# Alternating staging buffers for the last six transposed count pieces between ScalarE and GpSimd

A Trainium2 kernel in raw Bass, reviewed for correctness before it was run.

## The reference

~~~python
import numpy as np
import jax
import jax.numpy as jnp
def _softmax(x, axis=-1):
    return jax.nn.softmax(x, axis=axis)
def _gelu(x):
    return jax.nn.gelu(x, approximate=True)
def _silu(x):
    return jax.nn.silu(x)
def _sigmoid(x):
    return jax.nn.sigmoid(x)
def _layernorm(x, axis=-1, eps=1e-05):
    m = jnp.mean(x, axis=axis, keepdims=True)
    v = jnp.var(x, axis=axis, keepdims=True)
    return (x - m) / jnp.sqrt(v + eps)
def _scatter_add(tgt, idx, src, axis=0):
    return tgt.at[idx].add(src)
def _segment_sum(src, seg, n):
    return jax.ops.segment_sum(src, seg, n)
kernel_name = 'mk_gps_d1_gnn_r8_56791c'
def setup_inputs(seed: int=0):
    np.random.seed(seed)
    _w = jnp.asarray
    def _rec_inputs():
        import jax
        import jax.numpy as jnp
        _gk = jax.random.key(seed)
        x = -0.0002117 + 1 * jax.random.normal(jax.random.fold_in(_gk, 1), (1250, 512), jnp.float32)
        _s = jax.random.randint(jax.random.fold_in(_gk, 2), (10000,), 0, 1250, jnp.int32)
        _d = jax.random.randint(jax.random.fold_in(_gk, 3), (10000,), 0, 1250, jnp.int32)
        _loop = jnp.arange(1250, dtype=jnp.int32)
        src = jnp.concatenate([_s, _d, _loop])
        dst = jnp.concatenate([_d, _s, _loop])
        _o = jnp.argsort(dst, stable=True)
        src = src[_o]
        dst = dst[_o]
        return (x, src, dst)
    x, src, dst = _rec_inputs()
    def _L0_gnn_setup():
        import jax, jax.numpy as jnp
        import numpy as np
        N = 6250
        IN_CH = 512
        OUT_CH = 512
        DEG = 32
        E = N * DEG
        key = jax.random.key(seed)
        kx, kwc, kwn, kb, ke = jax.random.split(key, 5)
        x = jax.random.normal(kx, (N, IN_CH), dtype=jnp.float32)
        bound = 1.0 / np.sqrt(IN_CH)
        wc = jax.random.uniform(kwc, (IN_CH, OUT_CH), minval=-bound, maxval=bound, dtype=jnp.float32)
        wn = jax.random.uniform(kwn, (IN_CH, OUT_CH), minval=-bound, maxval=bound, dtype=jnp.float32)
        bias = jax.random.uniform(kb, (OUT_CH,), minval=-bound, maxval=bound, dtype=jnp.float32)
        src = jnp.repeat(jnp.arange(N, dtype=jnp.int64), DEG)
        dst = jax.random.randint(ke, (E,), 0, N, dtype=jnp.int64)
        edge_index = jnp.stack([src, dst], axis=0)
        return {'x': x, 'wc': wc, 'wn': wn, 'bias': bias, 'edge_index': edge_index}
    _L0_gnn_all = _L0_gnn_setup()
    _L0_gnn_in = {k: v for k, v in _L0_gnn_all.items() if k in ('wc', 'wn', 'bias')}
    del _L0_gnn_all
    def _L0_mix_setup():
        import jax, jax.numpy as jnp
        import numpy as np
        HEADS = 8
        DIM_HEAD = 64
        EPS = 1e-05
        def layer_norm(x, gamma):
            mu = jnp.mean(x, axis=-1, keepdims=True)
            var = jnp.var(x, axis=-1, keepdims=True)
            return (x - mu) * jax.lax.rsqrt(var + EPS) * gamma
        key = jax.random.key(seed)
        k1, k2, k3 = jax.random.split(key, 3)
        b, n, dim = (4, 2048, 512)
        hidden = HEADS * DIM_HEAD
        x = jax.random.normal(k1, (b, n, dim), dtype=jnp.float32)
        norm_gamma = jnp.ones((dim,), dtype=jnp.float32)
        w_qkv = jax.random.normal(k2, (hidden * 3, dim), dtype=jnp.float32) * dim ** (-0.5)
        w_out = jax.random.normal(k3, (dim, hidden), dtype=jnp.float32) * hidden ** (-0.5)
        out_gamma = jnp.ones((dim,), dtype=jnp.float32)
        return {'x': x, 'norm_gamma': norm_gamma, 'w_qkv': w_qkv, 'w_out': w_out, 'out_gamma': out_gamma}
    _L0_mix_all = _L0_mix_setup()
    _L0_mix_in = {k: v for k, v in _L0_mix_all.items() if k in ('norm_gamma', 'w_qkv', 'w_out', 'out_gamma')}
    del _L0_mix_all
    def _L0_ffn_setup():
        import jax, jax.numpy as jnp
        import numpy as np
        DIM = 512
        FFN_DIM = 1408
        GROUP = 128
        EPS = 1e-05
        def _quantize_weight(w, group_size):
            o, i = w.shape
            wg = w.reshape(o, i // group_size, group_size)
            scale = jnp.mean(jnp.abs(wg), axis=-1, keepdims=True) + EPS
            wq = jnp.clip(jnp.round(wg / scale), -1.0, 1.0) * scale
            return wq.reshape(o, i)
        def _bitlinear(x, w, group_size=GROUP):
            wq = w + jax.lax.stop_gradient(_quantize_weight(w, group_size) - w)
            return jnp.einsum('bsd,fd->bsf', x, wq)
        key = jax.random.key(seed)
        k_x, k_g, k_u, k_d = jax.random.split(key, 4)
        x = jax.random.normal(k_x, (8, 512, DIM), dtype=jnp.float32)
        sd_in = 1.0 / np.sqrt(DIM)
        sd_ffn = 1.0 / np.sqrt(FFN_DIM)
        w_gate = jax.random.normal(k_g, (FFN_DIM, DIM), dtype=jnp.float32) * sd_in
        w_up = jax.random.normal(k_u, (FFN_DIM, DIM), dtype=jnp.float32) * sd_in
        w_down = jax.random.normal(k_d, (DIM, FFN_DIM), dtype=jnp.float32) * sd_ffn
        return {'x': x, 'w_gate': w_gate, 'w_up': w_up, 'w_down': w_down}
    _L0_ffn_all = _L0_ffn_setup()
    _L0_ffn_in = {k: v for k, v in _L0_ffn_all.items() if k in ('w_gate', 'w_up', 'w_down')}
    del _L0_ffn_all
    return {'x': x, 'src': src, 'dst': dst, 'L0_gnn_wc': _L0_gnn_in['wc'], 'L0_gnn_wn': _L0_gnn_in['wn'], 'L0_gnn_bias': _L0_gnn_in['bias'], 'L0_mix_norm_gamma': _L0_mix_in['norm_gamma'], 'L0_mix_w_qkv': _L0_mix_in['w_qkv'], 'L0_mix_w_out': _L0_mix_in['w_out'], 'L0_mix_out_gamma': _L0_mix_in['out_gamma'], 'L0_ffn_w_gate': _L0_ffn_in['w_gate'], 'L0_ffn_w_up': _L0_ffn_in['w_up'], 'L0_ffn_w_down': _L0_ffn_in['w_down']}
def reference(x, src, dst, L0_gnn_wc, L0_gnn_wn, L0_gnn_bias, L0_mix_norm_gamma, L0_mix_w_qkv, L0_mix_w_out, L0_mix_out_gamma, L0_ffn_w_gate, L0_ffn_w_up, L0_ffn_w_down):
    import jax
    import jax.numpy as jnp
    def _L0_gnn_ref(x, wc, wn, bias, edge_index):
        import jax, jax.numpy as jnp
        import numpy as np
        N = 6250
        IN_CH = 512
        OUT_CH = 512
        DEG = 32
        E = N * DEG
        alpha = x @ wc
        beta = x @ wn
        src, dst = (edge_index[0], edge_index[1])
        sums = jax.ops.segment_sum(beta[dst], src, num_segments=x.shape[0])
        counts = jax.ops.segment_sum(jnp.ones_like(src, dtype=beta.dtype), src, num_segments=x.shape[0])
        gamma = sums / counts[:, None]
        return alpha + gamma + bias
    def _L0_mix_ref(x, norm_gamma, w_qkv, w_out, out_gamma):
        import jax, jax.numpy as jnp
        import numpy as np
        HEADS = 8
        DIM_HEAD = 64
        EPS = 1e-05
        def layer_norm(x, gamma):
            mu = jnp.mean(x, axis=-1, keepdims=True)
            var = jnp.var(x, axis=-1, keepdims=True)
            return (x - mu) * jax.lax.rsqrt(var + EPS) * gamma
        b, n, dim = x.shape
        h, d = (HEADS, DIM_HEAD)
        scale = d ** (-0.5)
        x = layer_norm(x, norm_gamma)
        qkv = jnp.einsum('bnc,fc->bnf', x, w_qkv)
        q, k, v = jnp.split(qkv, 3, axis=-1)
        to_bhnd = lambda t: t.reshape(b, n, h, d).transpose(0, 2, 1, 3)
        q, k, v = (to_bhnd(q), to_bhnd(k), to_bhnd(v))
        q = jax.nn.softmax(q, axis=-1) * scale
        k = jax.nn.softmax(k, axis=-2)
        context = jnp.einsum('bhnd,bhne->bhde', k, v)
        out = jnp.einsum('bhde,bhnd->bhne', context, q)
        out = out.transpose(0, 2, 1, 3).reshape(b, n, h * d)
        out = jnp.einsum('bnf,cf->bnc', out, w_out)
        return layer_norm(out, out_gamma)
    def _L0_ffn_ref(x, w_gate, w_up, w_down):
        import jax, jax.numpy as jnp
        import numpy as np
        DIM = 512
        FFN_DIM = 1408
        GROUP = 128
        EPS = 1e-05
        def _quantize_weight(w, group_size):
            o, i = w.shape
            wg = w.reshape(o, i // group_size, group_size)
            scale = jnp.mean(jnp.abs(wg), axis=-1, keepdims=True) + EPS
            wq = jnp.clip(jnp.round(wg / scale), -1.0, 1.0) * scale
            return wq.reshape(o, i)
        def _bitlinear(x, w, group_size=GROUP):
            wq = w + jax.lax.stop_gradient(_quantize_weight(w, group_size) - w)
            return jnp.einsum('bsd,fd->bsf', x, wq)
        gate = _bitlinear(x, w_gate)
        up = _bitlinear(x, w_up)
        h = jax.nn.silu(gate) * up
        return _bitlinear(h, w_down)
    edge_index = jnp.stack([src, dst])
    xn = _layernorm(x, axis=-1)
    x = x + _L0_gnn_ref(xn, L0_gnn_wc, L0_gnn_wn, L0_gnn_bias, edge_index) + _L0_mix_ref(xn[None], L0_mix_norm_gamma, L0_mix_w_qkv, L0_mix_w_out, L0_mix_out_gamma)[0]
    x = x + _L0_ffn_ref(_layernorm(x, axis=-1)[None], L0_ffn_w_gate, L0_ffn_w_up, L0_ffn_w_down)[0]
    return x
_drawn_inputs = setup_inputs
def setup_inputs(seed=0):
    import zlib
    import numpy as np
    out = dict(_drawn_inputs(seed))
    spreads = {'L0_mix_norm_gamma': (1.0, 0.2), 'L0_mix_out_gamma': (1.0, 0.2)}
    factors = {'L0_gnn_bias': 3.627}
    for name, (base, spread) in spreads.items():
        noise = np.random.default_rng([zlib.crc32(name.encode()), seed]).standard_normal(out[name].shape)
        drawn = base * np.exp(spread * noise) if base else spread * noise
        out[name] = jnp.asarray(drawn.astype(out[name].dtype))
    for name, factor in factors.items():
        out[name] = (out[name] * factor).astype(out[name].dtype)
    return out
~~~

## The kernel before

This version passed the check below.

Parts that the change does not touch are left out, as marked.

~~~python
from contextlib import ExitStack
import concourse.bass as bass
from concourse import mybir
F32 = mybir.dt.float32
F16 = mybir.dt.float16
I32 = mybir.dt.int32
F8 = mybir.dt.float8e4
ALU = mybir.AluOpType
ACT = mybir.ActivationFunctionType
AX = mybir.AxisListType
EPS = 1e-5
W_SCALE = 64.0
X_SCALE = 32.0
Q_SCALE = 64.0
C_SCALE = 256.0
H_SCALE = 16.0
HEAD = 64
PARTS = ((0, 0), (1, 0), (0, 1))
def gps_layer(nc, x, src, dst, wc, wn, bias, g_norm, w_qkv, w_out, g_out, w_gate, w_up, w_down, out):
    N, D = x.shape
    E, = src.shape
    F = w_gate.shape[0]
    P = 125
    NT = N // P
    NCH = E // P
    ROWS = NCH // 2
    SPAN = 50
    NB = N // SPAN
    PAIR = 2 * P // SPAN
    PIECES = 6
    AT_PREP = 5
    POOL_GROUPS = 10
    AHEAD = 5
    MOST = 8
    GRP = 4
    K = D // 128
    FT = F // 128
    HEADS = D // HEAD
    NC3 = [(0, 417), (417, 417), (834, 416)]
    TILES_OF = [-(-(a + n) // P) for a, n in NC3]
    MIX = 1.0 / (Q_SCALE * C_SCALE * HEAD ** 0.5)
    UNDO = 1.0 / (W_SCALE * X_SCALE)
    assert N == NT * P and E == 2 * ROWS * P and D == 512 and w_qkv.shape[0] == 3 * D and F == FT * 128
    assert ROWS <= 128 and SPAN * NT <= 512 and 2 * P % SPAN == 0
    with ExitStack() as ctx:
        def sb(name, shape, dt):
            return ctx.enter_context(nc.sbuf_tensor(name, shape, dt))
        def sem(name):
            return ctx.enter_context(nc.semaphore(name))
        bank = [ctx.enter_context(nc.psum_tensor(f"bank{i}", [128, 512], F32)) for i in range(8)]
# ... lines 51 to 53 left out
        iota_lane = sb("iota_lane", [P, 128], F16)
        block_at = sb("block_at", [ROWS, NB], F32)
        chunk_up = sb("chunk_up", [ROWS, 2], F32)
        chunk_dn = sb("chunk_dn", [ROWS, 2], F32)
# ... lines 58 to 78 left out
        ext = sb("ext", [ROWS, 2, 2], F32)
        bounds = sb("bounds", [NB, 3], F32)
        brow = sb("brow", [1, 2 * NB + 1], I32)
        gsum = sb("gsum", [128, 2, 12], F32)
        gthr = sb("gthr", [128, 2, 3, 12], F32)
# ... lines 84 to 90 left out
        def view(at, shape, dt, zone=zone):
# ... lines 92 to 99 left out
            if len(shape) > 2:
                v = v.rearrange(f"p ({' '.join(names)}) -> p {' '.join(names)}", **{c: s for c, s in zip(names, shape[1:])})
            return v
        AT_OUT, AT_CN, AT_QKV, AT_KV = 9376, 11424, 15520, 21664
        counts = view(0, [P, NT, N], F16)
        counts_lo = view(6250, [P, NT, N], F8)
        woutT = view(AT_OUT, [128, 2, K, D], F16)
        wcn = view(AT_CN, [128, 2, K, 2 * D], F16)
# ... lines 108 to 114 left out
        oh_lane = [view(2054, [P, MOST, 126], F16, small), oh_lane1]
        stage_c = view(AT_KV + 9120, [P, NT * SPAN], F32)
        stage_t = view(AT_KV + 9620, [P, 4 * P], F32)
        e_lane = view(AT_KV + 10120, [P, NCH + MOST], F32)
        e_key = view(1876, [P, NCH + MOST], F32, small)
        cs_hi = [view(0, [P, NT, 2 * P], F16, small), view(AT_OUT, [P, NT, 2 * P], F16)]
        cs_lo = [view(1250, [P, NT, 2 * P], F8, small), view(AT_OUT + 1250, [P, NT, 2 * P], F8)]
        edges_i = view(0, [ROWS, 2, 2 * P], I32, small)
        edges = view(500, [ROWS, 2, 2, P], F32, small)
        ov = view(1000, [ROWS, 2, 4, NB], F32, small)
        tile_of = view(1200, [ROWS, 2, 2 * P], F32, small)
        qe, qn = xn[:, 0, :], xn[:, 1, :]
        ering = view(0, [P, 2, D], F32, small)
        kmax = view(2040, [P, D], F32, small)
        w2 = view(AT_CN, [128, 2, K, D], F16)
        ctxn = view(AT_CN + 2048, [128, 2, 128], F32)
        ctxT = view(AT_CN + 2304, [128, 2, 2, 128], F16)
        xn2 = view(0, [P, 2, D], F32, small)
        sg = view(1024, [128, 2, 417], F32, small)
        hf = view(1860, [128, 2, 417], F32, small)
        wraw = view(AT_QKV, [128, 2, 12, 128], F32)
        wa = view(AT_QKV + 3072, [128, 2, 12, 128], F32)
        wb_first = view(1024, [128, 12, 128], F32, small)
        wb = [view(at, [128, 12, 128], F32) for at in (AT_KV, FT * N)]
        wgu = view(AT_KV + 1536, [128, 2, 2, 2 * K * 128], F16)
        wdT = view(AT_KV + 3584, [128, 2, FT, D], F16)
        hT = view(0, [128, 2, FT, N], F16)
        S = {}
        def sems(text):
            for n in text.split():
                S[n] = sem(n)
        sems("""v_own p_own edge_in small_in gain_in x_in0 x_in1 x_in2 x_in3 x_in4 raw_in0 raw_in1 wr_in0 wr_in1
            g_ident g_const stats_v gcol_d r_ready r2_ready gT_mm
            edge_f edge_k bound_v bT_mm bp_mm brow_d oh_ready ex_ready ex_used cnt_mm cs_out cs_lo t_mm t_out t_lo
            prep_T prep_out prep_lo wcn_own wcn_hi wcn_lo cn_mm crec_d
            xn_ready xT_done xT_hi xT_lo beta_mm k_mm v_mm q_mm alpha_mm
            beta_hi beta_lo k_out kmax_d v_hi v_lo q_max q_sub q_exp q_sum q_rec q_norm qT_mm qT_hi qT_lo
            xb_done acc_done kmT_mm kmc_d kmb_mm k_sub k_exp ek_hi ek_lo v_one ctx_mm ctx_n ctxT_mm
            ctx_zero ctx_hi ctx_lo w2_mm w2_hi w2_lo gam_mm gam_d mix_mm mst_v mst_p mix_n mix_g x1_d x1_st x1_p x2_n
            x2T_mm x2_hi x2_lo wr_abs wr_scale wr_thr wr_a wr_b wr_q wr_T wr_hi wr_lo gu_mm sg_d hf_d h_hi h_lo dn_mm dn_d
            out_0 out_1""")
        def tiles(b):
            return b[:, 0:K * P].rearrange("p (k n) -> p k n", k=K)
        block = ctx.enter_context(nc.Block())
        def hidden(buffer, part, i):
            return buffer[:, part, bass.ds(i, 1), :].rearrange("p o n -> p (o n)")
        def piece(n):
            u0 = n % 3 * 4
            return n // 3, slice(u0 * P, min(u0 + 4, NT) * P)
        def bounds_at(engine, b):
            regs = [engine.alloc_register(f"bound_{b}_{n}") for n in range(2 * AHEAD)]
            engine.reg_load(regs, brow[0:1, 2 * b:2 * (b + AHEAD)])
            return {b + i: (engine.snap(regs[2 * i], min_val=0, max_val=NCH),
                            engine.snap(regs[2 * i + 1], min_val=0, max_val=NCH), regs[2 * i]) for i in range(AHEAD)}
        def pieces_at(b):
            pair, r = b // PAIR - 1, b % PAIR
            n = PIECES * pair
            return [] if pair < 0 else [n, n + 1] if r == 0 else [n + 1 + r]
        p0, w0 = PIECES * (NB // PAIR - 1), 3 * K
        TAIL = ([(0, w0), (0, w0 + 1)],
                [(1, p0), (1, p0 + 1), (0, w0 + 2), (1, p0 + 2), (1, p0 + 3)],
                [(0, w0 + 3), (1, p0 + 4), (1, p0 + 5)])
        def preps_at(b):
            n = b - AT_PREP
            return [n] if 0 <= n < 3 * K else []
        AT_TURN, AT_BIAS, AT_PRODUCT, AT_BETA = -1, 0, 1, 3
        def tile_at(b, first):
            return [t for t in range(NT) if t * 12 // 5 + first == b]
        @block.sync
        def _(sp):
            for a, e in enumerate((src, dst)):
                sp.dma_start(edges_i[:, a, :], e.rearrange("(r e) -> r e", e=2 * P)).then_inc(S["edge_in"], 16)
            sp.dma_start(grow[:], g_norm.rearrange("(k p) -> k p", p=128)).then_inc(S["small_in"], 16)
            sp.dma_start(rows_b[:], bias.rearrange("(a d) -> a d", a=1).broadcast_to([P, D])).then_inc(S["small_in"], 16)
            def load_raw(n):
                if n in (2, 3):
                    sp.wait_ge(S["wcn_lo"], n - 1)
                elif n >= 4:
                    sp.wait_ge(S["prep_T"], 4 * (n - 3))
                w = [wc, wn, w_qkv[0:D, :], w_qkv[D:2 * D, :], w_qkv[2 * D:3 * D, :], w_out][n]
                sp.dma_start(raw[:, n % 2, :, :], w.rearrange("(j p) c -> p j c", p=128)).then_inc(S[f"raw_in{n % 2}"], 16)
            for t in range(0, NT, 2):
                sp.dma_start(xr[:, t:t + 2, :], x[t * P:(t + 2) * P, :].rearrange("(t p) d -> p t d", p=P)).then_inc(S[f"x_in{t // 2}"], 16)
                if t < 4:
                    load_raw(t // 2)
            for n in range(2, 6):
                load_raw(n)
            sp.wait_ge(S["xb_done"], NT)
            sp.dma_start(rows_b[:], g_out.rearrange("(a d) -> a d", a=1).broadcast_to([P, D])).then_inc(S["gain_in"], 16)
            sp.wait_ge(S["v_mm"], NT)
            for i in range(FT):
                if i >= 2:
# ... lines 207 to 216 left out
                sp.dma_start(out[t * P:(t + 1) * P, :], xr[:, t, :]).then_inc(S[f"out_{t % 2}"], 16)
            for h in range(2):
                sp.wait_ge(S[f"out_{h}"], 16 * NT // 2)
        @block.gpsimd
        def _(g):
            n_own = [0]
            def own(ins):
                n_own[0] += 1
                ins.then_inc(S["p_own"], 1)
                g.wait_ge(S["p_own"], n_own[0])
            def iota(out, pattern, base, mult):
                g.iota(out, pattern, base=base, channel_multiplier=mult, allow_small_or_imprecise_dtypes=True).then_inc(S["g_const"], 1)
            iota(block_at[:], [[SPAN, NB]], 0, 0)
            iota(chunk_up[:], [[1, 2]], 1, 2)
            iota(chunk_dn[:], [[-1, 2]], NCH, -2)
            g.memset(ident[:], 0.0).then_inc(S["g_ident"], 1)
            g.wait_ge(S["g_ident"], 1)
            g.affine_select(out=ident[:], in_=ident[:], compare_op=ALU.not_equal, fill=1.0, base=0,
                            pattern=[[-1, 128]], channel_multiplier=1).then_inc(S["g_ident"], 1)
            iota(iota_key[:].rearrange("p (u d) -> p u d", u=NT), [[1, NT], [NT, SPAN]], 0, 0)
            iota(iota_lane[:], [[1, 128]], 0, 0)
            g.memset(e_lane[:, NCH:NCH + MOST], -1.0).then_inc(S["g_const"], 1)
            g.memset(e_key[:, NCH:NCH + MOST], -1.0).then_inc(S["g_const"], 1)
            g.memset(ones_h[:], 1.0).then_inc(S["g_const"], 1)
            g.memset(halfpow[:], -0.5).then_inc(S["g_const"], 1)
            g.wait_ge(S["g_ident"], 2)
            g.tensor_copy(ident_h[:], ident[:]).then_inc(S["g_const"], 1)
            g.wait_ge(S["g_const"], 10)
            def prep_low(n):
                g.wait_ge(S["prep_out"], n + 1)
                to, k = (wqkvT, n % K) if n < 3 * K else (woutT, n % K)
                d = slice((n // K) * D, (n // K + 1) * D) if n < 3 * K else slice(0, D)
                g.tensor_tensor(to[:, 1, k, d], stage_w[:, n % 2, :], to[:, 0, k, d], ALU.subtract).then_inc(S["prep_lo"], 1)
            def span_low(b):
                g.wait_ge(S["cs_out"], b + 1)
                pair, d = b // PAIR % 2, slice(b % PAIR * SPAN, (b % PAIR + 1) * SPAN)
                if b % PAIR == 0 and b >= 2 * PAIR:
                    g.wait_ge(S["t_mm"], PIECES * (b // PAIR - 1))
                g.tensor_tensor(cs_lo[pair][:, :, d], stage_c.rearrange("p (u d) -> p u d", u=NT), cs_hi[pair][:, :, d], ALU.subtract, saturate=False).then_inc(S["cs_lo"], 1)
            def piece_low(n):
                g.wait_ge(S["t_out"], n + 1)
                m, d = piece(n)
                g.tensor_tensor(counts_lo[:, m, d], stage_t[:, 0:d.stop - d.start], counts[:, m, d], ALU.subtract, saturate=False).then_inc(S["t_lo"], 1)
            def x_scales(t0, t1):
                g.wait_ge(S["stats_v"], t1)
                c = slice(t0, t1)
                own(g.tensor_scalar(nvar[:, c], mv[:, c, 1], EPS, None, ALU.add))
                own(g.tensor_tensor(rstd[:, c], nvar[:, c], halfpow[:, c], ALU.pow))
                own(g.tensor_tensor(nmean[:, c], mv[:, c, 0], rstd[:, c], ALU.mult))
                g.tensor_scalar(nmean[:, c], nmean[:, c], -1.0, None, ALU.mult).then_inc(S["r_ready"], 1)
                own(g.tensor_tensor(nvar[:, c], rstd[:, c], rstd[:, c], ALU.mult))
                own(g.tensor_tensor(nvar[:, c], nvar[:, c], mv[:, c, 1], ALU.mult))
                own(g.tensor_scalar(nvar[:, c], nvar[:, c], EPS, None, ALU.add))
                own(g.tensor_tensor(r2k[:, c], nvar[:, c], halfpow[:, c], ALU.pow))
                own(g.tensor_scalar(r2v[:, c], r2k[:, c], X_SCALE * UNDO, None, ALU.mult))
                g.tensor_scalar(r2k[:, c], r2k[:, c], UNDO, None, ALU.mult).then_inc(S["r2_ready"], 1)
            def bias_in(t):
                g.wait_ge(S["xn_ready"], t + 1)
                g.tensor_tensor(xr[:, t, :], xr[:, t, :], rows_b[:], ALU.add).then_inc(S["xb_done"], 1)
            def wcn_low(i):
                g.wait_ge(S["wcn_hi"], i + 1)
                g.tensor_tensor(wcn[:, 1, :, i * D:(i + 1) * D], raw[:, i % 2, :, :], wcn[:, 0, :, i * D:(i + 1) * D], ALU.subtract).then_inc(S["wcn_lo"], 1)
            x_scales(0, 2)
            wcn_low(0)
            g.wait_ge(S["small_in"], 32)
            for b in range(NB):
                if b == 3:
                    x_scales(4, NT)
                if b == 0:
                    wcn_low(1)
                    x_scales(2, 4)
                span_low(b)
                for n in preps_at(b):
                    prep_low(n)
                for n in pieces_at(b):
                    piece_low(n)
                for t in tile_at(b, AT_BIAS):
                    bias_in(t)
            for at in TAIL[0] + TAIL[1] + TAIL[2]:
                (piece_low if at[0] else prep_low)(at[1])
            g.wait_ge(S["cnt_mm"], NB)
            g.wait_ge(S["t_lo"], 3 * NT)
            for h in range(2):
                g.memset(vp[:, h, :, :, 128:129].rearrange("p t k o -> p (t k) o"), 1.0 - h).then_inc(S["v_one"], 1)
            g.wait_ge(S["beta_mm"], NT)
            g.wait_ge(S["alpha_mm"], NT)
            g.memset(ctxT, 0.0).then_inc(S["ctx_zero"], 1)
            for t in range(NT):
                g.wait_ge(S["ek_hi"], t + 1)
                g.tensor_tensor(ek[:, t, 1, :], ering[:, t % 2, :], ek[:, t, 0, :], ALU.subtract).then_inc(S["ek_lo"], 1)
            def mix_stats(t):
                m = mst[:, t % 2, :]
# ... lines 309 to 323 left out
            def quantise_low(i):
# ... lines 325 to 330 left out
                if i == 0:
                    g.wait_ge(S["kmT_mm"], 1)
                low = wb_first if i < 2 else wb[i % 2]
                th = gthr[:, i % 2, :, :]
                for j in range(12 if i < 2 else POOL_GROUPS):
                    ins = g.tensor_scalar(low[:, j, :], wraw[:, i % 2, j, :], th[:, 2, j:j + 1], th[:, 0, j:j + 1], ALU.is_lt, ALU.mult)
                ins.then_inc(S["wr_b"], 1)
                g.wait_ge(S["wr_b"], i + 1)
                g.wait_ge(S["wr_a"], i + 1)
                g.tensor_tensor(wa[:, i % 2, :, :], wa[:, i % 2, :, :], low, ALU.subtract).then_inc(S["wr_q"], 1)
            quantise_low(0)
            quantise_low(1)
# ... lines 343 to 353 left out
        def _(pe):
            def triple(to, stat, mov, pairs, first=True, last=True):
                n, total = 0, 3 * len(pairs)
                for p in pairs:
                    for a, m in PARTS:
                        ins = pe.matmul(to, stat(a, p), mov(m, p), start=first and n == 0, stop=last and n == total - 1)
                        n += 1
                return ins
            def turn_x(t):
                pe.wait_ge(S["xn_ready"], t + 1)
# ... lines 364 to 400 left out
            def count(b):
# ... lines 402 to 409 left out
                with pe.If_ne(more, 0):
                    with pe.Fori(lo + MOST, lo + (extra + MOST), GRP):
                        w = pe.snap(visit, min_val=0, max_val=NB * (NCH + GRP))
                        for q in range(GRP):
                            pe.wait_ge(S["ex_ready"], w + (q + 1))
                            pe.matmul(to, oh_lane[other][:, q, 0:P], oh_key[:, other * MOST + q, :], start=False, stop=True, skip_group_check=True).then_inc(S["ex_used"], 1)
                        pe.reg_add(visit, visit, GRP)
                pe.matmul(bank[b % 2][0:1, 511:512], ones_h[:], ones_h[:], start=False, stop=True, skip_group_check=True).then_inc(S["cnt_mm"], 1)
            bound = {}
            def turn_counts(n):
                m, d = piece(n)
                pair, e = m // 2, slice(m % 2 * P, m % 2 * P + P)
                pe.wait_ge(S["cs_lo"], PAIR * (pair + 1))
                if n >= 2:
                    pe.wait_ge(S["t_out"], n - 1)
                for u in range(d.start // P, d.stop // P):
                    to = bank[2 + n % 2][0:P, u * P - d.start:(u + 1) * P - d.start]
# ... lines 427 to 458 left out
            def turn_q(t):
# ... lines 460 to 462 left out
                else:
                    pe.wait_ge(S["t_out"], 3 * NT)
                for k in range(K):
                    ins = pe.transpose(bank[2][:, k * P:(k + 1) * P], qn[:, k * 128:(k + 1) * 128], ident[0:P, 0:P])
                ins.then_inc(S["qT_mm"], 1)
            pe.wait_ge(S["prep_lo"], 3 * K)
            for t in range(NT):
# ... lines 470 to 478 left out
                if t < 2:
                    pe.wait_ge(S["cs_out"], NB)
                else:
                    pe.wait_ge(S["k_out"], t - 1)
# ... lines 483 to 498 left out
            ins.then_inc(S["kmT_mm"], 1)
            pe.wait_ge(S["t_lo"], 3 * NT)
            pe.wait_ge(S["q_sub"], NT)
            for u in range(NT):
                for m in range(NT):
                    pe.matmul(bank[6][0:P, u:u + 1], counts[:, m, u * P:(u + 1) * P], ones_h[:], start=m == 0, stop=m == NT - 1, skip_group_check=True)
            with pe.If(over):
                for u in range(NT):
                    for m in range(NT):
                        pe.matmul(bank[6][0:P, u:u + 1], counts[:, m, u * P:(u + 1) * P], ones_h[:], start=m == 0, stop=False, skip_group_check=True)
                        pe.matmul(bank[6][0:P, u:u + 1], counts_lo[:, m, u * P:(u + 1) * P], ones_h[:], start=False, stop=m == NT - 1, skip_group_check=True)
            pe.matmul(bank[6][0:1, 511:512], ones_h[:], ones_h[:], start=False, stop=True, skip_group_check=True).then_inc(S["cn_mm"], 1)
            pe.wait_ge(S["kmc_d"], 1)
            for k in range(K):
# ... lines 513 to 515 left out
            def gamma(t):
# ... lines 517 to 519 left out
                for m in range(NT):
                    for c in range(2):
                        if m == NT - 1 and c == 1:
                            with pe.If(over):
                                for o in range(NT):
                                    pe.matmul(to, counts_lo[:, o, t * P:(t + 1) * P], betas[:, 0, o, :], start=False, stop=False)
                        ins = pe.matmul(to, counts[:, m, t * P:(t + 1) * P], betas[:, c, m, :], start=m == 0 and c == 0, stop=m == NT - 1 and c == 1)
                ins.then_inc(S["gam_mm"], 1)
            def mix(t):
# ... lines 529 to 573 left out
            for t in range(NT):
# ... lines 575 to 579 left out
                if 2 <= t < 8:
                    n = t - 2
                    turn_w(n // 3, n % 3, n // 3, n - 1 if n >= 2 else None)
            def gate_up(i, half, u, turn=True, first=False):
                pe.wait_ge(S["wr_lo"], u + 2)
                for c, (n0, nn) in enumerate(NC3):
                    if first:
                        pe.wait_ge(S["x2_lo"], TILES_OF[c])
                    else:
                        pe.wait_ge(S["hf_d"], u + (c - 2))
                    for z in range(2):
                        if first and c < 2:
                            turn_x1(NT - 4 + 2 * c + z)
                        ins = triple(bank[2 * c + z][:, 0:nn], lambda a, k: wgu[:, half, a, (z * K + k) * 128:(z * K + k + 1) * 128],
                                     lambda m, k: qT[:, m, k, n0:n0 + nn], range(K))
                    ins.then_inc(S["gu_mm"], 1)
                    if turn:
                        turn_w(i + 1, c, 1 - half, u + (3 + c - 1))
            gate_up(0, 0, 0, turn=False, first=True)
            with pe.Fori(1, FT - 2, 2) as i:
                for e in range(2):
                    gate_up(i + e, (1 + e) % 2, i * 3 + 3 * e)
            gate_up(FT - 2, 1, 3 * (FT - 2))
            gate_up(FT - 1, 0, 3 * (FT - 1), turn=False)
            def down(t, half):
                triple(bank[half][0:P, :], lambda a, i: hT[:, a, i, bass.ds(t * P, P)], lambda m, i: wdT[:, m, i, :], range(FT)).then_inc(S["dn_mm"], 1)
            pe.wait_ge(S["wr_lo"], 3 * FT)
            for t in range(2):
                pe.wait_ge(S["h_lo"], 3 * FT - 2)
                down(t, t)
            pe.wait_ge(S["h_lo"], 3 * FT)
            with pe.Fori(1, NT // 2) as two:
                for e in range(2):
                    pe.wait_ge(S["dn_d"], two * 2 + (e - 1))
                    down(two * 2 + e, e)
        @block.scalar
        def _(s):
            def prep_out(n):
                g, k = n // K, n % K
                s.wait_ge(S["prep_T"], n + 1)
                if n >= 2:
                    s.wait_ge(S["prep_lo"], n - 1)
                if n == 3 * K:
                    s.wait_ge(S["t_mm"], PIECES * 4)
                by = gcol[:, k:k + 1] if g < 3 else W_SCALE
                to = wqkvT[:, 0, k, g * D:(g + 1) * D] if g < 3 else woutT[:, 0, k, :]
                s.activation(to, bank[4][:, :], ACT.Copy, scale=by)
                s.activation(stage_w[:, n % 2, :], bank[4][:, :], ACT.Copy, scale=by).then_inc(S["prep_out"], 1)
            def span_out(b):
                s.wait_ge(S["cnt_mm"], b + 1)
                if b:
                    s.wait_ge(S["cs_lo"], b)
                if b % PAIR == 0 and b >= 2 * PAIR:
                    s.wait_ge(S["t_mm"], PIECES * (b // PAIR - 1))
                p = bank[b % 2][0:P, 0:NT * SPAN]
                s.activation(cs_hi[b // PAIR % 2][:, :, b % PAIR * SPAN:(b % PAIR + 1) * SPAN], p.rearrange("p (u d) -> p u d", u=NT), ACT.Copy)
                s.activation(stage_c, p, ACT.Copy).then_inc(S["cs_out"], 1)
            def piece_out(n):
                s.wait_ge(S["t_mm"], n + 1)
                if n:
                    s.wait_ge(S["t_lo"], n)
                m, d = piece(n)
                p = bank[2 + n % 2][0:P, 0:d.stop - d.start]
                s.activation(counts[:, m, d], p, ACT.Copy)
                s.activation(stage_t[:, 0:d.stop - d.start], p, ACT.Copy).then_inc(S["t_out"], 1)
            def norm(t):
                s.wait_ge(S["r_ready"], min(t // 2 + 1, 3))
                if t >= 2:
                    s.wait_ge(S["xT_done"], t - 1)
                s.activation(xn[:, t % 2, :], xr[:, t, :], ACT.Identity, bias=nmean[:, t:t + 1], scale=rstd[:, t:t + 1]).then_inc(S["xn_ready"], 1)
            def xT_high(t):
                s.wait_ge(S["xT_done"], t + 1)
                s.activation(qT[:, 0, :, t * P:(t + 1) * P], tiles(bank[5]), ACT.Copy, scale=X_SCALE).then_inc(S["xT_hi"], 1)
            def wcn_high(i):
                s.wait_ge(S[f"raw_in{i}"], 16)
                s.activation(wcn[:, 0, :, i * D:(i + 1) * D], raw[:, i, :, :], ACT.Copy, scale=W_SCALE).then_inc(S["wcn_own"], 1)
                s.wait_ge(S["wcn_own"], i + 1)
                s.activation(raw[:, i, :, :], raw[:, i, :, :], ACT.Copy, scale=W_SCALE).then_inc(S["wcn_hi"], 1)
            norm(0)
            norm(1)
            wcn_high(0)
            s.wait_ge(S["gcol_d"], 1)
            for b in range(NB):
                if b == 0:
                    xT_high(0)
                    wcn_high(1)
                span_out(b)
                for t in tile_at(b + 1, AT_TURN):
                    if t >= 2:
                        norm(t)
                for t in tile_at(b, AT_TURN):
                    xT_high(t)
                for n in preps_at(b):
                    prep_out(n)
                for n in pieces_at(b):
                    piece_out(n)
                for t in tile_at(b, AT_PRODUCT):
                    s.wait_ge(S["beta_mm"], t + 1)
                    s.activation(betas[:, 0, t, :], bank[6][0:P, :], ACT.Copy, scale=1.0 / W_SCALE).then_inc(S["beta_hi"], 1)
            def tail(n):
                for at in TAIL[n]:
                    (piece_out if at[0] else prep_out)(at[1])
            s.wait_ge(S["r2_ready"], 3)
            tail(0)
            for t in range(NT):
                s.wait_ge(S["q_sub"], t + 1)
                s.activation(qe, qe, ACT.Exp, scale=r2k[:, t:t + 1]).then_inc(S["q_exp"], 1)
# ... lines 687 to 689 left out
                if t == 8:
                    s.wait_ge(S["prep_lo"], 4 * K)
                s.activation(kf[:, t, :], bank[t % 2][0:P, :], ACT.Copy, scale=r2k[:, t:t + 1]).then_inc(S["k_out"], 1)
                if t == 0:
                    tail(2)
                if t:
                    s.wait_ge(S["qT_mm"], t)
                    s.activation(qT[:, 0, :, (t - 1) * P:t * P], tiles(bank[2]), ACT.Copy, scale=Q_SCALE).then_inc(S["qT_hi"], 1)
                s.wait_ge(S["v_mm"], t + 1)
                s.activation(vp[:, 0, t, :, 0:128], bank[5 - t % 2][0:P, :].rearrange("p (k e) -> p k e", k=K), ACT.Copy, scale=r2v[:, t:t + 1]).then_inc(S["v_hi"], 1)
            s.wait_ge(S["qT_mm"], NT)
            s.activation(qT[:, 0, :, (NT - 1) * P:NT * P], tiles(bank[2]), ACT.Copy, scale=Q_SCALE).then_inc(S["qT_hi"], 1)
            for t in range(NT):
                s.wait_ge(S["k_sub"], t + 1)
# ... lines 704 to 706 left out
                s.wait_ge(S["k_exp"], t + 1)
                s.activation(ek[:, t, 0, :], ering[:, t % 2, :], ACT.Copy).then_inc(S["ek_hi"], 1)
            s.wait_ge(S["ctx_zero"], 1)
            for k in range(K):
# ... lines 711 to 713 left out
                for h in range(2):
                    d = slice(64 * h, 64 * h + 64)
                    ins = s.activation(ctxT[d, k % 2, 0, d], bank[6][d, d], ACT.Copy, scale=C_SCALE)
                ins.then_inc(S["ctx_hi"], 1)
                s.wait_ge(S["w2_mm"], k + 1)
                s.activation(w2[:, 0, k, :], bank[7][:, :], ACT.Copy, scale=1.0 / W_SCALE).then_inc(S["w2_hi"], 1)
            def mix_out(t):
                m = mst[:, t % 2, :]
# ... lines 722 to 730 left out
            def x2_high(t):
                s.wait_ge(S["x2T_mm"], t + 1)
                s.activation(qT[:, 0, :, t * P:(t + 1) * P], tiles(bank[4 + t % 2]), ACT.Copy, scale=X_SCALE).then_inc(S["x2_hi"], 1)
            def w_high(i, g, half, u, reused=True):
                s.wait_ge(S["wr_T"], u + (g + 1))
                if g < 2 and reused:
                    s.wait_ge(S["gu_mm"], u - 3)
                to = wgu[:, half, 0, g * D:(g + 1) * D] if g < 2 else hidden(wdT, 0, i)
                s.activation(to, bank[6 + (3 * half + g) % 2][:, :], ACT.Copy, scale=W_SCALE).then_inc(S["wr_hi"], 1)
            for t in range(NT):
                mix_out(t)
# ... lines 742 to 745 left out
                if 2 <= t < 8:
                    i = (t - 2) // 3
                    w_high(i, (t - 2) % 3, i, 3 * i, reused=False)
            x1_norm(NT - 3)
            x2_high(NT - 4)
            x1_norm(NT - 2)
            x2_high(NT - 3)
            x1_norm(NT - 1)
            def gated(i, half, u, turn=True, first=False):
                for c, (n0, nn) in enumerate(NC3):
                    if first and c == 1:
                        x2_high(NT - 2)
                        x2_high(NT - 1)
# ... lines 759 to 763 left out
                    s.wait_ge(S["hf_d"], u + (c + 1))
                    s.activation(hidden(hT, 0, i)[:, n0:n0 + nn], hf[:, slot, 0:nn], ACT.Copy).then_inc(S["h_hi"], 1)
                    if turn:
                        w_high(i + 1, c, 1 - half, u + 3)
# ... lines 768 to 774 left out
        def _(v):
# ... lines 776 to 780 left out
            def qT_low(t):
                v.wait_ge(S["qT_hi"], t + 1)
                d = slice(t * P, (t + 1) * P)
                v.scalar_tensor_tensor(qT[:, 1, :, d], tiles(bank[2]), Q_SCALE, qT[:, 0, :, d], ALU.mult, ALU.subtract).then_inc(S["qT_lo"], 1)
            def stats(t):
                v.wait_ge(S[f"x_in{t // 2}"], 16)
# ... lines 787 to 812 left out
            own(v.tensor_tensor(bounds[:, 2:3], bounds[:, 0:1], bounds[:, 1:2], ALU.subtract))
            v.tensor_scalar(bounds[:, 0:1], bounds[:, 2:3], float(MOST), 0.0, ALU.subtract, ALU.max).then_inc(S["bound_v"], 1)
            v.wait_ge(S["bT_mm"], 2)
            for h in range(2):
# ... lines 817 to 822 left out
            own(v.tensor_reduce(span[:, 0:1], row[:, 0:NB], AX.X, ALU.max))
            v.tensor_scalar(brow[:, 2 * NB:2 * NB + 1], span[:, 0:1], float(2048 // P - MOST), None, ALU.is_gt).then_inc(S["brow_d"], 1)
            stats(0)
            stats(1)
# ... lines 827 to 853 left out
            def xT_low(t):
                v.wait_ge(S["xT_hi"], t + 1)
                d = slice(t * P, (t + 1) * P)
                v.scalar_tensor_tensor(qT[:, 1, :, d], tiles(bank[5]), X_SCALE, qT[:, 0, :, d], ALU.mult, ALU.subtract).then_inc(S["xT_lo"], 1)
            bound = {}
            for b in range(NB):
# ... lines 860 to 867 left out
                for t in tile_at(b, AT_BETA):
                    v.wait_ge(S["beta_hi"], t + 1)
                    v.scalar_tensor_tensor(betas[:, 1, t, :], bank[6][0:P, :], 1.0 / W_SCALE, betas[:, 0, t, :], ALU.mult, ALU.subtract).then_inc(S["beta_lo"], 1)
                    v.wait_ge(S["alpha_mm"], t + 1)
                    v.wait_ge(S["xb_done"], t + 1)
# ... lines 873 to 876 left out
            for t in range(NT):
# ... lines 878 to 881 left out
                if t:
                    v.wait_ge(S["q_norm"], t)
                v.tensor_tensor(heads(qe), qb, spread(qmx[:]), ALU.subtract).then_inc(S["q_sub"], 1)
                v.wait_ge(S["k_out"], t + 1)
                if t == 0:
# ... lines 887 to 901 left out
                if t == 0:
                    v.wait_ge(S["cnt_mm"], NB)
                if t == 6:
                    v.wait_ge(S["t_lo"], 3 * NT)
                v.scalar_tensor_tensor(vp[:, 1, t, :, 0:128], bank[5 - t % 2][0:P, :].rearrange("p (k e) -> p k e", k=K), r2v[:, t:t + 1], vp[:, 0, t, :, 0:128], ALU.mult, ALU.subtract).then_inc(S["v_lo"], 1)
            v.wait_ge(S["kmT_mm"], 1)
            v.tensor_reduce(kmaxc[:], tiles(bank[7]), AX.X, ALU.max).then_inc(S["kmc_d"], 1)
# ... lines 909 to 914 left out
            def group_scales(i, half, reused=True):
                th = gthr[:, half, :, :]
                v.wait_ge(S[f"wr_in{half}"], i * 24 + (24 if half else 48))
                v.tensor_reduce(gsum[:, half, :], wraw[:, half, :, :], AX.X, ALU.add, apply_absolute_value=True).then_inc(S["wr_abs"], 1)
                v.wait_ge(S["wr_abs"], i + 1)
# ... lines 920 to 938 left out
            for t in range(NT):
                v.tensor_tensor(kf[:, t, :], kf[:, t, :], bank[7][0:P, :], ALU.subtract).then_inc(S["k_sub"], 1)
                if t == 2:
                    qT_low(NT - 1)
# ... lines 943 to 961 left out
            for k in range(K):
# ... lines 963 to 970 left out
                v.wait_ge(S["w2_hi"], k + 1)
                v.scalar_tensor_tensor(w2[:, 1, k, :], bank[7][:, :], 1.0 / W_SCALE, w2[:, 0, k, :], ALU.mult, ALU.subtract).then_inc(S["w2_lo"], 1)
            gamma_out(8)
            def mix_stats(t):
# ... lines 975 to 988 left out
            def x2_low(t):
                v.wait_ge(S["x2_hi"], t + 1)
                d = slice(t * P, (t + 1) * P)
                v.scalar_tensor_tensor(qT[:, 1, :, d], tiles(bank[4 + t % 2]), X_SCALE, qT[:, 0, :, d], ALU.mult, ALU.subtract).then_inc(S["x2_lo"], 1)
            def w_low(i, g, half, u):
                v.wait_ge(S["wr_hi"], u + (g + 1))
                d = slice(g * D, (g + 1) * D)
                hi, lo = [(wgu[:, half, a, d] if g < 2 else hidden(wdT, a, i)) for a in range(2)]
                v.scalar_tensor_tensor(lo, bank[6 + (3 * half + g) % 2][:, :], W_SCALE, hi, ALU.mult, ALU.subtract).then_inc(S["wr_lo"], 1)
            for t in range(NT + 2):
                if t < NT:
# ... lines 1000 to 1011 left out
            x2_low(NT - 3)
            def gated(i, half, u, turn=True, first=False):
                for c, (n0, nn) in enumerate(NC3):
                    if first and c == 1:
# ... lines 1016 to 1024 left out
                    hi, lo = [hidden(hT, a, i)[:, n0:n0 + nn] for a in range(2)]
                    v.tensor_tensor(lo, hf[:, slot, 0:nn], hi, ALU.subtract).then_inc(S["h_lo"], 1)
                    if turn:
                        w_low(i + 1, c, 1 - half, u + 3)
# ... lines 1029 to 1039 left out
_INS = ["x", "src", "dst", "L0_gnn_wc", "L0_gnn_wn", "L0_gnn_bias", "L0_mix_norm_gamma", "L0_mix_w_qkv", "L0_mix_w_out",
        "L0_mix_out_gamma", "L0_ffn_w_gate", "L0_ffn_w_up", "L0_ffn_w_down"]
def kernel(**inputs):
# ... lines 1043 to 1047 left out
    for name in _INS:
        a = np.ascontiguousarray(inputs[name])
        arrays[f"in_{name}"] = a
        args.append(nc.dram_tensor(f"in_{name}", a.shape, mybir.dt.from_np(a.dtype), kind="ExternalInput").ap())
    out = nc.dram_tensor("out", inputs["x"].shape, F32, kind="ExternalOutput").ap()
# ... lines 1053 to 1055 left out
~~~

## The change

Each transposed count piece is copied from PSUM twice by ScalarE: once as fp16 into `counts`, and once as fp32 into a staging buffer from which GpSimd forms the low part `counts_lo`. With a single `stage_t`, ScalarE had to wait for GpSimd after every piece. The count spans are finished by the tail, so `stage_c` is idle there. The change lets odd pieces from 24 on use `stage_c`, giving a two-deep ring in which ScalarE can run one piece ahead of GpSimd.

~~~diff
--- before.py
+++ after.py
@@ -160,8 +160,10 @@
             return buffer[:, part, bass.ds(i, 1), :].rearrange("p o n -> p (o n)")
         def piece(n):
             u0 = n % 3 * 4
             return n // 3, slice(u0 * P, min(u0 + 4, NT) * P)
+        def staged(n):
+            return stage_c if n >= PIECES * (NB // PAIR - 1) and n % 2 else stage_t
         def bounds_at(engine, b):
             regs = [engine.alloc_register(f"bound_{b}_{n}") for n in range(2 * AHEAD)]
             engine.reg_load(regs, brow[0:1, 2 * b:2 * (b + AHEAD)])
             return {b + i: (engine.snap(regs[2 * i], min_val=0, max_val=NCH),
@@ -255,9 +257,9 @@
                 g.tensor_tensor(cs_lo[pair][:, :, d], stage_c.rearrange("p (u d) -> p u d", u=NT), cs_hi[pair][:, :, d], ALU.subtract, saturate=False).then_inc(S["cs_lo"], 1)
             def piece_low(n):
                 g.wait_ge(S["t_out"], n + 1)
                 m, d = piece(n)
-                g.tensor_tensor(counts_lo[:, m, d], stage_t[:, 0:d.stop - d.start], counts[:, m, d], ALU.subtract, saturate=False).then_inc(S["t_lo"], 1)
+                g.tensor_tensor(counts_lo[:, m, d], staged(n)[:, 0:d.stop - d.start], counts[:, m, d], ALU.subtract, saturate=False).then_inc(S["t_lo"], 1)
             def x_scales(t0, t1):
                 g.wait_ge(S["stats_v"], t1)
                 c = slice(t0, t1)
                 own(g.tensor_scalar(nvar[:, c], mv[:, c, 1], EPS, None, ALU.add))
@@ -635,14 +637,17 @@
                 s.activation(cs_hi[b // PAIR % 2][:, :, b % PAIR * SPAN:(b % PAIR + 1) * SPAN], p.rearrange("p (u d) -> p u d", u=NT), ACT.Copy)
                 s.activation(stage_c, p, ACT.Copy).then_inc(S["cs_out"], 1)
             def piece_out(n):
                 s.wait_ge(S["t_mm"], n + 1)
-                if n:
+                if n > PIECES * (NB // PAIR - 1):
+                    s.wait_ge(S["t_lo"], n - 1)
+                    s.wait_ge(S["cs_lo"], NB)
+                elif n:
                     s.wait_ge(S["t_lo"], n)
                 m, d = piece(n)
                 p = bank[2 + n % 2][0:P, 0:d.stop - d.start]
                 s.activation(counts[:, m, d], p, ACT.Copy)
-                s.activation(stage_t[:, 0:d.stop - d.start], p, ACT.Copy).then_inc(S["t_out"], 1)
+                s.activation(staged(n)[:, 0:d.stop - d.start], p, ACT.Copy).then_inc(S["t_out"], 1)
             def norm(t):
                 s.wait_ge(S["r_ready"], min(t // 2 + 1, 3))
                 if t >= 2:
                     s.wait_ge(S["xT_done"], t - 1)
~~~

## The check

The check is the build for the chip, then a run in the instruction-level simulator with its race detector on. The run must end, and the outputs must be finite and agree with the reference within bounds. The ways it can end:

A. it passes
B. a data race: two accesses to the same memory (SBUF, PSUM or DRAM) that nothing orders, a PSUM bank conflict among them
C. a semaphore race: a wait that different increments can meet, or an increment or clear that is not ordered with a wait and can change what the wait sees
D. deadlock or hang: instructions wait on each other for ever, whether the build finds the cycle, the simulator stops, or the run times out
E. NaN or inf turns up in an output or on the way
F. wrong values: finite, but they differ from the reference by more than the check allows
G. a read of memory that was never written or still holds another tile's data, or an access out of bounds
H. the build refuses the kernel: no space, an operand or instruction that the hardware rules do not allow, or a check of the builder such as low-precision accumulation
I. the chip stops the program with an error

## The review, before the run

Sizes: P=125, NT=10, E=21250, NCH=170, NB=25, PAIR=5, PIECES=6. There are 30 pieces. Pieces 0–23 run in the span loop and 24–29 in `TAIL`. `staged(n)` gives `stage_c` for 25, 27 and 29, and `stage_t` otherwise.

**Ring counts.**
- Piece 24 still takes the `elif` and waits `t_lo` >= 24.
- Piece 25 waits `t_lo` >= 24 and `cs_lo` >= 25, so every `span_low` read of `stage_c` is over.
- Piece 26 waits 25, so piece 24 has left `stage_t`. Piece 27 waits 26, so 25 has left `stage_c`. Pieces 28 and 29 wait 27 and 28.
- Only GpSimd increments `t_lo`, in piece order. Safe.

**Deadlock.** All 25 `span_low` calls precede the tail on GpSimd, and the other waits only became weaker. Safe.

**Shape and contents.** `stage_c` has 500 fp32 columns and a piece takes 500 or 250. Writer and reader both slice `0:d.stop - d.start`. Values and dtypes are unchanged.

**PSUM.** `bank[2 + n % 2]` is still reused behind `t_out` >= n-1. ScalarE increments `t_out` after its second copy. Safe.

**What later lies over the staging buffers.** This is the doubtful place.
- The views from AT_KV pack as raw (4096 words), `stage_w` (1024) and `oh_key` (4000), ending at 9120. `stage_c` is 9120–9620 and `stage_t` is 9620–10120.
- The `kf` and `vp` definitions are left out, but the waits reveal them. `kf` takes 5120 words from AT_KV: its tile 8 starts at 4096, on `stage_w`, which explains `if t == 8: s.wait_ge(S["prep_lo"], 4 * K)`.
- `vp` then starts at 5120 or later. Its guards agree, since `cnt_mm` covers `oh_key` and `t_lo` covers `stage_t`.
- `vp` is indexed `[P, 2, NT, K, W]` in fp16 with W at least 129. One half is 20W words and one tile 2W.
- For W=129 the low half starts at 7700. Tile 5 is 8990–9248, tile 6 is 9248–9506 and tile 7 is 9506–9764. W=130 gives 9020–9280 for tile 5.

So `v_lo` reaches `stage_t` at tile 7, but reaches `stage_c` already at tile 5. Any W >= 129 puts the end of tile 5 at 9248 or later. VectorE's guard is `if t == 6: v.wait_ge(S["t_lo"], 3 * NT)`. That was early enough for `stage_t`, but it is one tile late for `stage_c`.

**Does anything else order the pair?** GpSimd's `piece_low(29)` reads `stage_c[:, 0:250]`, words 9120–9370. VectorE's `v_lo` at t=5 writes into 9120–9248.
- ScalarE finishes `tail(2)` at t=0, before `v_hi`. That orders ScalarE's own staging writes before `v_lo`.
- ScalarE's last wait there proves only `t_lo` >= 28, so pieces up to 27 are read. Pieces 28 and 29 remain open. Piece 28 uses `stage_t`, which the t=6 wait covers. Piece 29 is not covered at t=5.
- PE's `turn_q` waits on `t_out`, which shows the staging write and not GpSimd's read. PE's `t_lo` wait comes after the q/k/v loop.
- ScalarE's `prep_lo` >= 16 wait comes at t=8, and `prep_low(15)` precedes `piece_low(28)` on GpSimd anyway.
- GpSimd's later signals (`v_one`, `ctx_zero`) have no visible waiter before tile 5.

The old use of `stage_c` needed no guard here. `cs_lo` was already behind PE's `turn_counts`, then `t_mm`, then ScalarE, then `v_hi`. The new use removes that protection. GpSimd will normally have finished long before tile 5, so values should be right. The missing edge is what a race detector reports.

**GpSimd's ones column in `vp`.** Its memset follows its own `t_lo` >= 30 wait. Safe.

Least trusted: `v_lo` at t=5 over `stage_c`, with the `t_lo` wait still at t=6. The remaining doubt is the unseen `vp` definition and the left-out VectorE lines.

A 0.15, B 0.77, C 0.02, D 0.02, E 0.005, F 0.015, G 0.01, H 0.005, I 0.005

Forecast: B.

## The result

The version failed with a data race.

~~~text
RaceCondition: Single-core race (core 0)
WRITE(zone) without proper synchronization with prior op READ(zone) which is Pool instruction #130, but this WRITE is only synchronized with Pool instructions through #127.
Prior Instruction I-392 :  PL TensorTensor wait:S[t_out]>=30 out=[dt.float8e4@zone_set+37250:[[127936, 125], [1, 250]]] in=[dt.float32@zone_set+30784:[[31984, 125], [1, 250]], dt.float16@zone_set+12250:[[63968, 125], [1, 250]]] op=AluOpType.subtract  update:S[t_lo]++1
Current Instruction I-11469 : DVE TensorScalarPtr wait:S[v_hi]>=6 out=[dt.float16@zone_set+61368:[[63968, 125], [130, 4], [1, 128]]] in=[dt.float32@bank4_set:[[512, 125], [1, 512]], dt.float32@r2v_set+5:[[10, 125], [1, 1]], dt.float16@zone_set+56168:[[63968, 125], [130, 4], [1, 128]]] op0=AluOpType.mult reverse0=False op1=AluOpType.subtract reverse1=False apply_transpose=False is_tensor_scalar_addr=False is_scalar_tensor_tensor=True is_tensor_tensor_scan=False negate_second_output=False  update:S[v_lo]++1
~~~

## The repair

A later version passed the same check. Against the failing version:

~~~diff
--- before.py
+++ after.py
@@ -900,19 +900,19 @@
                 v.wait_ge(S["q_rec"], t + 1)
                 if t:
                     v.wait_ge(S["qT_mm"], t)
                 v.tensor_tensor(heads(qn), heads(qe), spread(qsum[:]), ALU.mult).then_inc(S["q_norm"], 1)
                 if t:
                     qT_low(t - 1)
                 v.wait_ge(S["v_hi"], t + 1)
                 if t == 0:
                     v.wait_ge(S["cnt_mm"], NB)
-                if t == 6:
+                if t == 5:
                     v.wait_ge(S["t_lo"], 3 * NT)
                 v.scalar_tensor_tensor(vp[:, 1, t, :, 0:128], bank[5 - t % 2][0:P, :].rearrange("p (k e) -> p k e", k=K), r2v[:, t:t + 1], vp[:, 0, t, :, 0:128], ALU.mult, ALU.subtract).then_inc(S["v_lo"], 1)
             v.wait_ge(S["kmT_mm"], 1)
             v.tensor_reduce(kmaxc[:], tiles(bank[7]), AX.X, ALU.max).then_inc(S["kmc_d"], 1)
             def gamma_out(t):
                 v.wait_ge(S["gam_mm"], t + 1)
                 v.wait_ge(S["acc_done"], t + 1)
                 if t == 0:
                     v.wait_ge(S["crec_d"], 1)
~~~

## Why

The fault is that an odd tail piece now lives in `stage_c`. The guard on VectorE that protects the staging area was placed for `stage_t` only.

The prior access is a Pool TensorTensor with `wait:S[t_out]>=30`. That is `piece_low(29)`, since `piece_low(n)` waits `n + 1`. The piece is odd and beyond 24, so `staged(29)` is `stage_c`. It has 29 % 3 = 2, so it covers 250 columns.

Its fp32 input starts at `zone_set+30784`. That is AT_KV + 9120 = 21664 + 9120, the start of `stage_c`. It reads words 30784 to 31033.

The current access is the VectorE `scalar_tensor_tensor` into `vp[:, 1, t, :, 0:128]`. Its `wait:S[v_hi]>=6` gives t = 5.
- Its output starts at half-word 61368, which is word 30684, or AT_KV + 9020.
- The pattern `[130, 4], [1, 128]` reaches half-word 61885, which is word 30942.
- The two accesses therefore overlap from word 30784 to word 30942, less the two unwritten half-words after each block of 128.

The high half of the same tile is at 56168, so one half is 5200 half-words and one tile is 520, or 260 words. Relative to AT_KV, the low half's tile 4 ends at 9020, tile 5 is 9020–9280, tile 6 is 9280–9540 and tile 7 is 9540–9800.

`stage_t` begins at 9620, so tile 7 was the first to reach it, and `if t == 6:` was early enough. `stage_c` begins at 9120, so tile 5 reaches it one trip before that wait.

What did order the two engines was the path through ScalarE. Before its copy of piece 29, `piece_out(29)` waits `s.wait_ge(S["t_lo"], n - 1)`, which is 28. That proves pieces up to 27 are read. The copy comes in `tail(2)` at t = 0, before the `v_hi` increments that VectorE waits for.

On GpSimd the code order after `piece_low(27)` is `prep_low(15)`, `piece_low(28)`, `piece_low(29)`, one tensor instruction each. If the read is #130, then `piece_low(27)` is #127, exactly the "through #127" of the message. Piece 28 reads `stage_t`, which tile 5 does not touch, so piece 29 is the only read left open in tile 5's words.

In the earlier version the last read of `stage_c` was in `span_low(24)`. PE's `turn_counts` waits for `cs_lo` 25 before the last pieces, so that read was already ordered before `v_lo`.

The repair changes one line, `if t == 6:` to `if t == 5:`. VectorE now waits for `t_lo` of 3 * NT = 30 before tile 5, so every piece has been read. Later tiles follow in VectorE's order, and tile 4 stops below 9120, so no earlier wait is needed.

This cures the fault: it adds the missing edge at the first trip that needs it. It adds no cycle, because `piece_low(29)` depends on `tail(2)` at t = 0 and not on VectorE's tile 5. The repaired version passed. No line of the repair is unrelated, and the two-deep ring itself is kept unchanged.

The failing run does not show whether the output values were right. The definition of `vp` is left out above; its place is taken from the addresses in the message.

## On a chip

It could do harm on a chip. The Trainium skill's page "Trainium Architecture — The Big Picture" says the engines run in parallel and that unsynchronised access to the same memory is a real hazard, so a late GpSimd read would take `vp` data for counts and spoil `counts_lo` for piece 29. In the matmul lines printed above, `counts_lo` is used only under `with pe.If(over)`, so the damage would show only when that branch is taken; how likely GpSimd is to be that late is not shown.

## The review in hindsight

The review was right in the letter, the two instructions and the missing edge. The step that decided it was asking what later lies over the staging words, and computing the low half of `vp` per tile: "W=130 gives 9020–9280 for tile 5." The message gives exactly that start, and W is 130.

It then compared the result with the guard `if t == 6: v.wait_ge(S["t_lo"], 3 * NT)` and did not stop there. It looked for another path and found that ScalarE's last wait proves only `t_lo` >= 28. That leaves pieces 28 and 29 open, and only piece 29 lies in tile 5's words. The tool's "only synchronized with Pool instructions through #127" is the same statement.

The place of `vp` was inferred from the waits of `kf` and `vp`, since the definitions are left out above. The inference from AT_KV + 5120 agrees with the printed addresses: 56168 − 5 × 520 = 53568 half-words, or word 26784 = 21664 + 5120.

## What to carry to other kernels

When a change gives an idle buffer a second, later use, list every tensor that is laid over those bytes afterwards, and recheck each guard against the new last reader. A guard placed at a loop trip does nothing for addresses that an earlier trip reaches, so compute which trip first reaches the new buffer. A semaphore seen by way of a third engine proves only the count that engine waited for; in a two-deep ring the producer's waits before reusing a buffer do not cover the reads of the last pieces.
